# A change to a kernel

A Trainium2 kernel in raw Bass. Each change is traced through the code before it is run; then its result is given, and at the end why.

## The inputs

The reference program's inputs, by name, type and shape:

~~~text
x: float32 [3125, 256]
src: int32 [100000]
dst: int32 [100000]
edge_attr_32: float32 [100000, 32]
edge_type_3: int32 [100000]
L0_gnn_W_layer: float32 [256, 256]
L0_gnn_b_layer: float32 [256]
L0_gnn_w_a1: float32 [1, 256]
L0_gnn_b_a1: float32 [1]
L0_gnn_w_a2: float32 [1, 256]
L0_gnn_b_a2: float32 [1]
L0_ffn_attention_mask: float32 [8, 1, 1, 256]
L0_ffn_wr: float32 [256, 1]
L0_ffn_br: float32 [1]
L0_ffn_w1: float32 [256, 1024]
L0_ffn_b1: float32 [1024]
L0_ffn_w2: float32 [1024, 256]
L0_ffn_b2: float32 [256]
L1_gnn_weights: float32 [3, 3, 256, 256]
L1_gnn_roots: float32 [3, 256, 256]
L1_gnn_biases: float32 [3, 256]
L1_gnn_edge_w: float32 [32, 256]
L1_gnn_edge_b: float32 [256]
L1_ffn_Wr: float32 [256, 8]
L1_ffn_br: float32 [8]
L1_ffn_W1: float32 [8, 256, 512]
L1_ffn_b1: float32 [8, 512]
L1_ffn_W2: float32 [8, 512, 256]
L1_ffn_b2: float32 [8, 256]
L1_ffn_gamma: float32 [256]
L1_ffn_beta: float32 [256]
~~~

## The kernel

This version passes the check below. Parts that the changes do not touch are left out, as marked.

~~~python
import math
from contextlib import ExitStack
import concourse.bass as bass
from concourse import mybir
FP32 = mybir.dt.float32
BF16 = mybir.dt.bfloat16
FP16 = mybir.dt.float16
INT32 = mybir.dt.int32
ALU = mybir.AluOpType
ACT = mybir.ActivationFunctionType
X_AXIS = mybir.AxisListType.X
ds = bass.ds
P = 128
# ... lines 14 to 19 left out
EP, EC = 125, 800
# ... lines 21 to 27 left out
BKT_A, BKT_B = NT, R * NT
def slots_tiles(buckets):
    return -(-((E + buckets * (P - 1)) // P) // 8) * 8
TA, TB = slots_tiles(BKT_A), slots_tiles(BKT_B)
QB = TB // 4
TURN = 8
# ... lines 34 to 39 stand in the diff
RW = 34
MID = N // 2
HC = D + 2
AC = D + 1
def build(nc, t, out):
    ctx = ExitStack()
    with ctx:
# ... lines 47 to 49 left out
        def S(name):
            if name not in sems:
                sems[name] = ctx.enter_context(nc.semaphore(name))
            return sems[name]
        def turns(h):
            return (TB // 4 - h + TURN - 1) // TURN
# ... lines 56 to 59 left out
        def landed_before(l, h):
            return (64 * turns_G(h) if h < 5 else 0) + l * 64 * ((TB // 4 - h + XG - 1) // XG)
        def fed_before(l, h):
            staged = 2 * 16 * (EC // 80) if h >= 4 else 0
            return staged + (0 if l is None else (16 * turns_A(h) if h < 4 else 0) + l * 16 * turns(h))
        def kept_before(l, h):
            return l * 16 * ((TB // 4 - h + EW - 1) // EW)
        def dram(name, shape, dt=FP32):
            return nc.dram_tensor(name, shape, dt, kind="Internal").ap()
        def due(value):
            return not isinstance(value, int) or value > 0
        class Steps:
            def __init__(self, eng, name):
                self.eng, self.name, self.n = eng, name, 0
            def did(self, ins):
                ins.then_inc(S(self.name), 1)
                self.n += 1
            def settle(self):
                self.eng.wait_ge(S(self.name), self.n)
            def run(self, ins):
                self.did(ins)
                self.settle()
        def looped(eng, n, body):
            body(0)
            with eng.Fori(1, n - 1) as i:
                body(i)
            body(n - 1)
# ... lines 87 to 92 left out
        acc_mem = sb("acc_mem", [P, (BKT_B + 1) * AC])
        acc = acc_mem.rearrange("p (w c) -> p w c", c=AC)
        sort_mem = sb("sort_mem", [P, 7 * EC])
        keyA, keyB = (sort_mem[:EP, k * EC // 2:(k + 1) * EC // 2].bitcast(BF16) for k in range(2))
        dstm, segp = (sort_mem[:EP, (1 + k) * EC:(2 + k) * EC] for k in range(2))
        itemB = sort_mem[:EP, 3 * EC:5 * EC].rearrange("p (c e) -> p c e", c=2)
        tileA = sort_mem[:EP, 5 * EC:6 * EC]
        addrB = sort_mem[:, 6 * EC:7 * EC].bitcast(INT32)
        winpA, winpB = sb("winpA", [1, TA // 4], INT32), sb("winpB", [1, TB // 4], INT32)
        z_mem = sb("z_mem", [P, 5500])
        def z(lo, n, dt=FP32):
            assert lo + n <= 5500
# ... lines 105 to 117 left out
        raw = [acc_mem[:EP, k * EC:(k + 1) * EC].bitcast(INT32) for k in range(5)]
        src_i, dst_i, rel_i, hi_i, lo_i = raw
        o = 5 * EC
        cnt = acc_mem[:, o:o + EC]; o += EC
        cum = acc_mem[:, o:o + EC]; o += EC
        zeros = acc_mem[:, o:o + EC]; o += EC
        base_sb = acc_mem[:, o:o + 8 * BKT_B]; o += 8 * BKT_B
        base_r = acc_mem[:, o:o + 8 * BKT_B]; o += 8 * BKT_B
        base_p = [acc_mem[:, o + k * 4 * BKT_B:o + (k + 1) * 4 * BKT_B].bitcast(BF16) for k in range(3)]; o += 12 * BKT_B
        slotf = acc_mem[:EP, o:o + EC]; o += EC
        loA = acc_mem[:EP, o:o + EC // 2].bitcast(FP16); o += EC // 2
        iotaT = acc_mem[:, o:o + TB]; o += TB
        iota_h = acc_mem[:, o:o + TA // 2].bitcast(FP16); o += TA // 2
        winge = acc_mem[:, o:o + TB]; o += TB
        winbc = acc_mem[:, o:o + TB]; o += TB
        fill = acc_mem[:, o:o + 8 * RW]; o += 8 * RW
        kring = acc_mem[:, o:o + 4 * 192].bitcast(BF16).rearrange("p (k c) -> p k c", k=4); o += 4 * 192
        prod = [acc_mem[:EP, o + k * 384:o + (k + 1) * 384] for k in range(2)]; o += 2 * 384
        slotg = acc_mem[:EP, o:o + 40]; o += 40
# ... lines 137 to 142 stand in the diff
        o = NT * D
        attr_in = xnt_mem[:EP, o:o + 2 * 640].rearrange("p (h c f) -> p h c f", h=2, f=F_ATTR); o += 2 * 640
        erec_mem = xnt_mem[:EP, o:o + 40 * RW]; o += 40 * RW
        erec = erec_mem.rearrange("p (h c w) -> p h c w", h=2, c=20)
# ... lines 147 to 149 left out
        slot_i, row_i = (xnt_mem[:EP, o + k * 20:o + (k + 1) * 20].bitcast(INT32) for k in range(2)); o += 40
        assert o <= NT * D + NT * HC
        banks = ctx.enter_context(nc.psum_tensor("banks", [P, 8 * 512], FP32))[:]
        bank = [banks[:, 512 * k:512 * (k + 1)] for k in range(8)]
        proj = banks[:, 0:2048].rearrange("p (k n) -> p k n", k=4)
        o = 0
        recA = xn_mem[:, o:o + 2 * TA].rearrange("p (t c) -> p t c", c=2); o += 2 * TA
        winA = xn_mem[:, o:o + TA]; o += TA
        tone = xn_mem[:EP, o:o + 8 * TA // 2].bitcast(FP16).rearrange("p (h k t) -> p h k t", h=2, k=4)
        vmax = xn_mem[:, o:o + TA]; o += TA
        tbl = xn_mem[:, o:o + 3 * TA].bitcast(BF16).rearrange("p (t c s) -> p t c s", c=2, s=3); o += 3 * TA
        assert o <= NT * D
# ... lines 162 to 168 left out
        gidx = z(3136, 20, INT32).rearrange("p (h k) -> p h k", h=5)
# ... lines 170 to 173 left out
        o = (BKT_A + 1) * AC
        ta1 = acc_mem[:, o:o + TA]; o += TA
        tm = acc_mem[:, o:o + TA]; o += TA
        tx = acc_mem[:, o:o + TA]; o += TA
        ty = acc_mem[:, o:o + TA]; o += TA
        pay = acc_mem[:, o:o + 20 * HC].rearrange("p (h k c) -> p h k c", h=5, k=4); o += 20 * HC
        assert o <= acc_end
        stB = sort_mem[:, 0:80 * RW].rearrange("p (u c w) -> p u c w", u=4, c=20)
        stB_i = sort_mem[:, 80 * RW:80 * RW + 80].bitcast(INT32).rearrange("p (u c) -> p u c", u=4)
        assert 80 * RW + 80 <= 6 * EC
# ... lines 184 to 190 left out
        w_row = acc_mem[:, 0:NP_]
        o = NP_
        w1_sb = acc_mem[:, o:o + 2 * HID].rearrange("p (k f) -> p k f", k=2); o += 2 * HID
        w2_sb = acc_mem[:, o:o + 8 * D].rearrange("p (j d) -> p j d", d=D); o += 8 * D
        hid_sb = acc_mem[:, o:o + 2 * 8 * 512].rearrange("p (h j n) -> p h j n", h=2, j=8); o += 2 * 8 * 512
        seen = acc_mem[:, o:o + NP_ // 2].bitcast(BF16); o += NP_ // 2
        ycol = acc_mem[:, o:o + 2 * D].rearrange("p (h d) -> p h d", h=2); o += 2 * D
        assert o <= acc_end
# ... lines 199 to 209 left out
        rec, reci = ([(m_ if dt == FP32 else m_.bitcast(dt)).rearrange("p (k w) -> p k w", k=4) for m_ in rec_mem]
                     for dt in (FP32, INT32))
        at = z(512, 256).rearrange("p (h n) -> p h n", h=2)
        oneh = z(1024, 1024).rearrange("p (h k s) -> p h k s", h=2, k=4)
        msg = z(2048, 8 * AC).rearrange("p (h k c) -> p h k c", h=2, k=4)
# ... lines 215 to 221 left out
        winB = sort_mem[0:1, 16 * D:16 * D + TB].bitcast(INT32)
# ... lines 223 to 226 left out
        turned = sort_mem[:, 0:8 * D].rearrange("p (h n) -> p h n", h=2)
        flat = sort_mem[:, 8 * D:16 * D].rearrange("p (h m d) -> p h m d", h=2, m=4)
        inv = small[:, 320:395]
        biased = z(5000, D)
# ... lines 231 to 236 stand in the diff
        x_d = dram("x_d", [NP_, D])
        ew_d = dram("ew_d", [P, TB * D])
        x2_d = dram("x2_d", [NP_, D])
        tok_d = dram("tok_d", [1, NP_])
        baseB_d, baseA_d = dram("baseB_d", [3, EC * BKT_B], BF16), dram("baseA_d", [3, EC * BKT_A], BF16)
        SORT_B = dict(nb=BKT_B, T=TB, cols=5, bodies=EC // 20, key=keyB, base_d=baseB_d, winp=winpB, n=0)
        SORT_A = dict(nb=BKT_A, T=TA, cols=10, bodies=EC // 40, key=keyA, base_d=baseA_d, winp=winpA, n=1)
        GROUPS_B, GROUPS_A = EC // 5, EC // 10
        BODIES = EC // 20
        def hot(s, k, q):
            width = s["cols"] * s["nb"]
            return held[:, ds(q * width, width)] if s["n"] else kring[:, k, :width]
# ... lines 249 to 252 left out
        def _(sp):
            for dst, name in ((src_i, "src"), (dst_i, "dst"), (rel_i, "edge_type_3")):
                sp.dma_start(dst, t[name].rearrange("(p c) -> p c", c=EC)).then_inc(S("ids_loaded"), 16)
# ... lines 256 to 260 left out
            for k, name in enumerate(("L0_gnn_b_layer", "L0_gnn_w_a1", "L0_gnn_w_a2")):
                sp.dma_start(vecs[:, k, :], t[name].rearrange("(a d) -> a d", a=1).broadcast_to([P, D]))\
                    .then_inc(S("att_w_loaded"), 16)
            for k, name in enumerate(("L0_gnn_b_a1", "L0_gnn_b_a2")):
# ... lines 265 to 270 stand in the diff
                sp.dma_start(rows8[:, q:q + n, :], fill.rearrange("p (a c) -> p a c", a=1).broadcast_to([P, n, 8 * RW]))\
# ... lines 272 to 277 stand in the diff
                    sp.wait_ge(S(f"landed{h}"), turn * 64 + 64)
                    sp.dma_start(pay_d[:, ds((10 * i + j) * 4 * HC, 4 * HC)],
                                 pay[:, h, :, :].rearrange("p k c -> p (k c)")).then_inc(S(f"kept{h}"), 16)
            looped(sp, TA // 40, keep)
            keep(TA // 40, TA // 4 % 10)
            sp.wait_ge(S("addr_ready"), BODIES)
            for u in range(2):
                sp.wait_ge(S(f"edges_stored{u}"), BODIES // 2 * 16)
            def stage_edges(n):
                for u in range(4):
                    if due(n * 320):
                        sp.wait_ge(S(f"edges_put{u}"), n * 320)
                        sp.sem_inc(S("passed"), 1)
                    i = 4 * n + u
                    sp.dma_start(stB[:EP, u, :, :].rearrange("p c w -> p (c w)"),
                                 edge_d[:, ds(i * 20 * RW, 20 * RW)]).then_inc(S(f"fed{4 + u}"), 16)
                    sp.dma_start(stB_i[:EP, u, :], addrB[:EP, ds(i * 20, 20)]).then_inc(S(f"fed{4 + u}"), 16)
            looped(sp, BODIES // 4, stage_edges)
            for k in range(4):
                sp.dma_start(we[32 * k:32 * k + 32, :], t["L1_gnn_edge_w"]).then_inc(S("edge_w_loaded"), 16)
            sp.dma_start(be_f, t["L1_gnn_edge_b"].rearrange("(a d) -> a d", a=1).broadcast_to([P, D]))\
# ... lines 299 to 307 left out
            sp.dma_start(vecs[:, 0:LAYERS, :], t["L1_gnn_biases"].rearrange("(a l) d -> a l d", a=1).broadcast_to([P, LAYERS, D]))\
# ... lines 309 to 360 left out
            for c in range(2):
                e = sp.value_load(gate[0:1, 62 + c:63 + c].bitcast(INT32), min_val=0, max_val=NE - 1)
                sp.dma_start(w1_sb[:, :, c * FE:(c + 1) * FE],
                             t["L1_ffn_W1"][ds(e, 1), :, :].rearrange("e (k p) f -> p (e k) f", p=P)).then_inc(S("moe_w_loaded"), 16)
                sp.dma_start(w2_sb[:, 4 * c:4 * c + 4, :],
                             t["L1_ffn_W2"][ds(e, 1), :, :].rearrange("e (j p) d -> p (e j) d", p=P)).then_inc(S("moe_w_loaded"), 16)
                sp.dma_start(b1_sb[:, 4 * c:4 * c + 4],
                             t["b1_moe"][ds(e, 1), :, :].rearrange("e p j -> p (e j)")).then_inc(S("moe_w_loaded"), 16)
                sp.dma_start(vecs[:, c, :], t["L1_ffn_b2"][ds(e, 1), :].broadcast_to([P, D])).then_inc(S("moe_w_loaded"), 16)
# ... lines 370 to 381 left out
        def _(pool):
# ... lines 383 to 391 left out
            g.iota(iotaT, pattern=[[1, TB]], base=0, channel_multiplier=0,
# ... lines 393 to 395 left out
            g.memset(zeros, 0.0).then_inc(S("p_const"), 1)
            g.memset(pick, 0.0).then_inc(S("p_const"), 1)
            g.memset(tri_b, 1.0).then_inc(S("p_const"), 1)
            pool.wait_ge(S("p_const"), 10)
            g.memset(pick[:, 79:80], 1.0).then_inc(S("p_const"), 1)
# ... lines 401 to 406 stand in the diff
                    if due(turn * 16):
                        pool.wait_ge(S(f"kept{h}"), turn * 16)
                    if due(Q - 4):
                        pool.wait_ge(S("a2_kept"), Q - 4)
                    pool.wait_ge(S("gidx_staged"), Q + 1)
                    pool.sem_inc(S("passed_pool"), 1)
                    for k in range(4):
                        pool.indirect_dma_start(
                            out=pay[:, h, k, :], out_offset=None, in_=h_d,
                            in_offset=bass.IndirectOffsetOnAxis(ap=gidx[:, h, k:k + 1], axis=0))\
                            .then_inc(S(f"landed{h}"), 16)
            pool.wait_ge(S("h_stored"), 16)
            looped(pool, TA // 40, gather_h)
            gather_h(TA // 40, TA // 4 % 10)
            def scatter_edges(n):
                for u in range(4):
                    pool.wait_ge(S(f"fed{4 + u}"), n * 32 + 32)
                    pool.sem_inc(S("passed_pool"), 1)
                    for k in range(20):
# ... lines 426 to 432 stand in the diff
                    pool.wait_ge(S("x2_ready"), 1)
                    for u in range(4):
                        pool.wait_ge(S(f"edges_put{u}"), BODIES // 4 * 320)
# ... lines 436 to 442 stand in the diff
                    for h in range(quads):
                        Q = TURN * i + h
                        pool.wait_ge(S(f"fed{h}"), fed_before(l, h) + i * 16 + 16)
                        if due(2 * Q - 2 * XG + 2):
                            pool.wait_ge(S("multiplied"), l * 2 * QB + 2 * Q - 2 * XG + 2)
                        pool.sem_inc(S("passed_pool"), 1)
                        for k in range(4):
                            pool.indirect_dma_start(
                                out=xg[h % XG][:, k, :], out_offset=None, in_=x_d,
                                in_offset=bass.IndirectOffsetOnAxis(ap=reci[h][:, k, W_SRC:W_SRC + 1], axis=0))\
                                .then_inc(S(f"landed{h % XG}"), 16)
                looped(pool, TB // 4 // TURN, gather_x)
                gather_x(TB // 4 // TURN, TB // 4 % TURN)
        @block.scalar
        def _(act):
            a = nc.scalar
            attr = t["edge_attr_32"].rearrange("(p e) f -> p (e f)", e=EC)
# ... lines 460 to 463 left out
            def load_attr(i, h):
                if due(i - 1):
                    act.wait_ge(S("attr_hi"), 3 * i - 3)
                    if not isinstance(i, int):
                        act.sem_inc(S("passed"), 1)
                act.dma_start(attr_in[:, h, :, :].rearrange("p c f -> p (c f)"),
                              attr[:, ds(i * 640, 640)]).then_inc(S(f"attr_loaded{h}"), 16)
# ... lines 471 to 477 left out
            def load_rows(i, h):
                if due(4 * i + 2 * h - 2):
                    act.wait_ge(S("ranked"), GROUPS_A + 4 * i + 2 * h - 2)
                rows = baseB_d[:, ds((2 * i + h) * 10 * BKT_B, 10 * BKT_B)].rearrange("s (k c) -> s k c", k=2)
                act.dma_start(kringL[EP:, 2 * h:2 * h + 2, :5 * BKT_B], rows).then_inc(S(f"row{h}"), 16)
            def make_records(i, h, n):
# ... lines 484 to 487 left out
                a.activation(erec[:, h, :, W_SRC].bitcast(INT32), itemB[:, 0, ds(i * 20, 20)].bitcast(INT32), ACT.Copy)\
                    .then_inc(S("attr_hi"), 1)
                a.activation(erec[:, h, :, W_SEG], itemB[:, 1, ds(i * 20, 20)], ACT.Copy).then_inc(S("attr_hi"), 1)
            def store_edges(i, h):
                act.wait_ge(S("attr_hi"), 3 * i + 3)
                if not isinstance(i, int):
                    act.sem_inc(S("passed"), 1)
                act.dma_start(edge_d[:, ds(i * 20 * RW, 20 * RW)],
# ... lines 496 to 499 left out
            act.dma_start(held[EP:, :], baseA_d).then_inc(S("held_rows"), 16)
            sqrt_of_var(1)
            def put_values(Q, h):
                act.wait_ge(S("lo_ready"), Q + 1)
# ... lines 504 to 516 stand in the diff
                if due(turn * 64):
                    act.wait_ge(S(f"landed{h}"), turn * 64)
                act.sem_inc(S("passed"), 1)
                a.activation(gidx[:, h, :], recA[:, ds(Q * 4, 4), 0], ACT.Copy).then_inc(S("act_stepG"), 1)
                a.activation(gseg[:, h, :], recA[:, ds(Q * 4, 4), 1], ACT.Copy).then_inc(S("act_stepG"), 1)
                act.wait_ge(S("act_stepG"), Q * 2 + 2)
                act.sem_inc(S("passed"), 1)
                act.sem_inc(S("gidx_staged"), 1)
            def gather_side(n):
                for u in range(2):
                    i = 2 * n + u
                    first, last = isinstance(i, int) and i == 0, isinstance(i, int) and i == BODIES - 1
# ... lines 529 to 541 left out
            act.wait_ge(S("h_stored"), 16)
# ... lines 543 to 546 left out
            looped(act, BODIES // 2, gather_side)
            stage_quad(5 * BODIES, 0, BODIES)
            stage_quad(5 * BODIES + 1, 1, BODIES)
            store_edges(BODIES - 1, 1)
# ... lines 551 to 564 left out
            def load_pay(Q, h):
                if due(4 * Q - 12):
                    act.wait_ge(S("att_summed"), 4 * Q - 12)
                act.dma_start(pay[:, h, :, :].rearrange("p k c -> p (k c)"),
                              pay_d[:, ds(Q * 4 * HC, 4 * HC)]).then_inc(S(f"fed{h}"), 16)
# ... lines 570 to 618 left out
            for u in range(2):
                act.wait_ge(S(f"edges_stored{u}"), BODIES // 2 * 16)
# ... lines 621 to 625 left out
            act.dma_start(w_row, tok_d.broadcast_to([P, NP_])).then_inc(S("router_row"), 16)
# ... lines 627 to 629 left out
            for l in range(LAYERS):
# ... lines 631 to 682 left out
                act.wait_ge(S("flushed_b"), l * TB + TB)
# ... lines 684 to 687 left out
                def flatten(tt, h):
                    if due(2 * tt - 2):
                        act.wait_ge(S("flat_turned"), l * 2 * NT + 2 * tt - 2)
                    act.sem_inc(S("passed"), 1)
# ... lines 692 to 708 left out
        def _(pe):
# ... lines 710 to 756 left out
            looped(pe, SORT_A["bodies"], rank_A)
# ... lines 758 to 788 left out
            def put_columns(Q, h, first=False, final=False):
                for k in range(4):
                    pe.wait_ge(S("tiles_hot"), 4 * Q + k + 1)
                    pe.wait_ge(S("values_put"), 8 * Q + 2 * k + 2)
                    for v in range(2):
                        for b in range(2):
                            n = min(512, TA - 512 * b)
                            last = m.matmul(bank[2 * v + b][:, :n], lput[:, h, k, v, :], tone[:, h, k, 512 * b:512 * b + n],
                                            start=first and k == 0, stop=final and k == 3)
# ... lines 798 to 808 stand in the diff
                if due(Q - 1):
                    pe.wait_ge(S("v_maxed"), Q - 1)
                for k in range(4):
                    last = m.transpose(bank[h][:, k * P:(k + 1) * P], vsel[:, h, k, :], ident)
# ... lines 813 to 833 left out
            looped(pe, BODIES // 2, gather_side)
            turn_v(5 * BODIES, 0)
            turn_v(5 * BODIES + 1, 1)
# ... lines 837 to 916 left out
            for l in range(LAYERS):
# ... lines 918 to 938 left out
                def sums(Q):
                    pe.wait_ge(S("seg_ready"), l * QB + Q + 1)
                    for k in range(4):
# ... lines 942 to 944 left out
                        if tile >= 3:
                            pe.wait_ge(S("flushed_b"), l * TB + tile - 2)
# ... lines 947 to 964 left out
                pe.wait_ge(S("flushed_b"), l * TB + TB)
# ... lines 966 to 985 left out
                with pe.Fori(1, NT // 2) as i:
# ... lines 987 to 1005 left out
        def _(dve):
# ... lines 1007 to 1009 left out
            st.did(v.tensor_scalar(ident, iota, iota_col, None, ALU.is_equal))
            st.did(v.tensor_scalar(ident_b, iota, iota_col, None, ALU.is_equal))
            st.did(v.tensor_scalar(tri, iota, iota_col, None, ALU.is_gt))
            st.did(v.tensor_copy(iota_h, iotaT[:, :TA]))
            v.tensor_scalar(tri_b[:EP, :], iota[:EP, :], iota_col[:EP], None, ALU.is_gt).then_inc(S("const_ready"), 1)
            dve.wait_ge(S("ids_loaded"), 48)
            v.tensor_single_scalar(hi_i, src_i, 7, ALU.logical_shift_right).then_inc(S("dve_step"), 1); st.n += 1
            v.tensor_single_scalar(lo_i, src_i, 127, ALU.bitwise_and).then_inc(S("dve_step"), 1); st.n += 1
            st.did(v.tensor_copy(itemB[:, 0, :].bitcast(INT32), src_i))
            st.did(v.tensor_scalar(dstm, dst_i, float(-MID), None, ALU.add))
            st.settle()
            st.did(v.tensor_copy(keyA, hi_i))
            st.did(v.tensor_scalar(segp, lo_i, 1.0, None, ALU.add))
            st.settle()
            st.did(v.tensor_single_scalar(hi_i, dst_i, 7, ALU.logical_shift_right))
            st.did(v.tensor_single_scalar(lo_i, dst_i, 127, ALU.bitwise_and))
            st.settle()
# ... lines 1027 to 1033 stand in the diff
                def onehot(k, q):
                    kr = hot(s, k, q)[:EP].rearrange("p (c b) -> p c b", b=nb)
                    io = iota_b[:EP, 0:nb].rearrange("p (a b) -> p a b", a=1).broadcast_to([EP, cols, nb])
                    ky = s["key"][:, ds(q * cols, cols)].rearrange("p (c a) -> p c a", a=1).broadcast_to([EP, cols, nb])
                    return v.tensor_tensor(kr, io, ky, ALU.is_equal)
# ... lines 1039 to 1044 left out
                looped(dve, s["bodies"], count_body)
                half = EC // 2
# ... lines 1047 to 1050 left out
                for b in range(2):
                    dve.wait_ge(S("counts_turned"), n_ * 2 + b + 1)
                    st.did(v.tensor_copy(cnt[:nb, b * half:(b + 1) * half].rearrange("p (g c) -> p c g", c=cols),
                                         bank[2 + b][:nb, :half].rearrange("p (c g) -> p c g", c=cols)))
                st.settle()
                v.tensor_tensor_scan(cum[:nb], cnt[:nb], zeros[:nb], 0.0, ALU.add, ALU.add).then_inc(S("counts_read"), 1)
                dve.wait_ge(S("counts_read"), n_ + 1)
                ti = small[:nb, 2:3].bitcast(INT32)
                st.run(v.tensor_scalar(ti, cum[:nb, EC - 1:EC], 127.0, None, ALU.add))
                st.run(v.tensor_single_scalar(small[:nb, 3:4].bitcast(INT32), ti, 7, ALU.logical_shift_right))
                v.tensor_copy(small[:nb, 1:2], small[:nb, 3:4].bitcast(INT32)).then_inc(S("tiles_ready"), 1)
                dve.wait_ge(S("tilesum"), n_ + 1)
                dve.wait_ge(S("tiles_ready"), n_ + 1)
                st.did(v.tensor_scalar(small[:nb, 4:5], bank[2][:nb, 0:1], 128.0, None, ALU.mult))
# ... lines 1065 to 1068 left out
                if n_:
                    st.run(v.tensor_copy(small[:nb, 6:7], bank[2][:nb, 0:1]))
                    dve.wait_ge(S("winge_ready"), n_ + 1)
                    st.did(v.scalar_tensor_tensor(winhot[:nb, :], iotaT[:nb, :T], small[:nb, 6:7], winge[:nb, :T],
# ... lines 1073 to 1075 left out
                if n1 < 8 * nb:
                    st.did(v.tensor_copy(base_sb[:100, n1:8 * nb], bank[4][:100, n1 - 450:8 * nb - 450]))
# ... lines 1078 to 1085 left out
                dve.sem_inc(S("base_ready"), 1)
                dve.wait_ge(S("win_summed"), n_ + 1)
                w = winbc
                st.did(v.tensor_scalar(w[:, :512], bank[5][:, :], float(nb), None, ALU.min))
                st.run(v.tensor_scalar(w[:, 512:T], bank[6][:, :T - 512], float(nb), None, ALU.min))
                four = w[0:1, :T].rearrange("p (a b) -> p a b", b=4)
                upper = winge[0:1, :T // 4].bitcast(INT32)
                st.did(v.scalar_tensor_tensor(s["winp"], four[:, :, 1], 128.0, four[:, :, 0], ALU.mult, ALU.add))
                st.run(v.scalar_tensor_tensor(upper, four[:, :, 3], 128.0, four[:, :, 2], ALU.mult, ALU.add))
                st.run(v.tensor_single_scalar(upper, upper, 14, ALU.logical_shift_left))
                st.run(v.tensor_tensor(s["winp"], s["winp"], upper, ALU.bitwise_or))
            def rank_A(i):
                for k in range(4):
                    q = i * 4 + k
                    dve.wait_ge(S("ranked"), q + 1)
                    v.tensor_tensor(prod[k % 2][:, :10 * BKT_A], bank[k % 2][:EP, :10 * BKT_A],
                                    hot(SORT_A, k, q)[:EP], ALU.mult).then_inc(S("rank_masked"), 1)
# ... lines 1103 to 1106 left out
                dve.wait_ge(S("rank_summed"), i * 4 + 4)
                v.tensor_scalar(slotf[:, ds(i * 40, 40)], slotg[:, :40], 0.0, None, ALU.add).then_inc(S("slots_kept"), 1)
                dve.wait_ge(S("slots_kept"), i + 1)
            def split_slots():
# ... lines 1111 to 1116 stand in the diff
                for k in range(4):
                    kr = hot_late(k)[:EP].rearrange("p (c b) -> p c b", b=BKT_B)
                    io = iota_b[:EP, 0:BKT_B].rearrange("p (a b) -> p a b", a=1).broadcast_to([EP, 5, BKT_B])
                    ky = keyB[:, ds((i * 4 + k) * 5, 5)].rearrange("p (c a) -> p c a", a=1).broadcast_to([EP, 5, BKT_B])
                    v.tensor_tensor(kr, io, ky, ALU.is_equal).then_inc(S("onehot2"), 1)
            def late_group(i, k):
                q = i * 4 + k
                dve.wait_ge(S("ranked"), GROUPS_A + q + 1)
                v.tensor_tensor(prodL[k % 2][:, :5 * BKT_B], bank[2 + k % 2][:EP, :5 * BKT_B],
                                hot_late(k)[:EP], ALU.mult).then_inc(S("rank_masked"), 1)
# ... lines 1127 to 1130 left out
            def late_address(i):
# ... lines 1132 to 1138 left out
                v.scalar_tensor_tensor(addrB[:EP, ds(i * 20, 20)], row_i, float(TB), slot_i, ALU.mult, ALU.add)\
                    .then_inc(S("addr_ready"), 1)
                dve.wait_ge(S("addr_ready"), i + 1)
            def norm_stats(src, tt):
                st.run(v.bn_stats(stats[:, tt, :], src[:, tt, :]))
                st.did(v.bn_aggr(mv[:, tt, :], stats[:, tt, :]))
            def layer_norm(n, dst, done, src=x_sb, stats_made=False, group=NT, then=None):
                if not stats_made:
                    for tt in range(NT):
                        st.did(v.bn_stats(stats[:, tt, :], src[:, tt, :]))
                    st.settle()
                    for tt in range(NT):
                        st.did(v.bn_aggr(mv[:, tt, :], stats[:, tt, :]))
# ... lines 1152 to 1156 left out
                for t0 in range(0, NT, group):
# ... lines 1158 to 1163 left out
                    dve.sem_inc(S(done), 1)
            count(SORT_B)
            count(SORT_A)
            looped(dve, SORT_A["bodies"], rank_A)
# ... lines 1168 to 1171 left out
            st.did(v.memset(htab[:, :, D:D + 1], 1.0))
# ... lines 1173 to 1184 left out
            for c, dst in ((1, a1), (2, a2)):
                for t0 in range(0, NT, 5):
                    vb = vecs[:, c:c + 1, :].broadcast_to([P, 5, D])
                    st.run(v.tensor_tensor(dots, htab[:, t0:t0 + 5, :D], vb, ALU.mult))
                    st.run(v.tensor_reduce(dst[:, t0:t0 + 5], dots, X_AXIS, ALU.add))
            st.did(v.tensor_scalar(a1, a1, small[:, 320:321], None, ALU.add))
            st.run(v.tensor_scalar(a2, a2, small[:, 321:322], None, ALU.add))
            st.run(v.tensor_reduce(gmin[:, 0:1], a2, X_AXIS, ALU.min, negate=True))
            dve.sem_inc(S("head_step"), 1)
            dve.wait_ge(S("head_pe"), 1)
            st.run(v.tensor_reduce(gmin[0:1, 1:2], bank[7][0:1, 0:P], X_AXIS, ALU.max))
            dve.sem_inc(S("head_step"), 1)
            dve.wait_ge(S("head_pe"), 2)
            st.run(v.tensor_copy(gmin[:, 1:2], bank[7][:, 256:257]))
            st.did(v.tensor_scalar(a1, a1, gmin[:, 1:2], None, ALU.subtract))
            st.run(v.tensor_scalar(htab[:, :, D + 1], a2, gmin[:, 1:2], None, ALU.add))
            dve.sem_inc(S("htab_ready"), 1)
            dve.wait_ge(S("head_pe"), 3)
            st.run(v.tensor_copy(a1t[:BKT_A, :], bank[7][:BKT_A, 0:P]))
            dve.sem_inc(S("head_step"), 1)
            st.run(v.tensor_scalar(winA, winbc[:, :TA], float(BKT_A - 1), None, ALU.min))
            def hot_columns(Q, h):
# ... lines 1207 to 1226 stand in the diff
            for b in range(2):
                n = min(512, TA - 512 * b)
                v.tensor_copy(ta1[:, 512 * b:512 * b + n], bank[6 + b][:, :n]).then_inc(S("head_step"), 1)
            dve.wait_ge(S("head_step"), 5)
            st.did(v.memset(tx[:, 0:1], 0.0))
            st.did(v.memset(ty[:, TA - 1:], 0.0))
            st.did(v.tensor_tensor(tx[:, 1:], winA[:, 1:], winA[:, :TA - 1], ALU.is_equal))
            st.did(v.tensor_tensor(ty[:, :TA - 1], winA[:, 1:], winA[:, :TA - 1], ALU.is_equal))
            st.run(v.memset(acc_mem[:, :(BKT_A + 1) * AC], 0.0))
            dve.wait_ge(S("h_stored"), 16)
            def maxima(Q, h):
                dve.wait_ge(S("v_turned"), Q + 1)
                if not isinstance(Q, int):
                    dve.sem_inc(S("passed"), 1)
                v.tensor_reduce(vmax[:, ds(Q * 4, 4)], bank[h].rearrange("p (k e) -> p k e", k=4), X_AXIS, ALU.max)\
                    .then_inc(S("v_maxed"), 1)
            def select(Q, h, g_, turn):
# ... lines 1244 to 1247 left out
                for k in range(4):
                    last = v.tensor_scalar(vsel[:, h, k, :], iota, gseg[:, g_, k:k + 1], pay[:, g_, k, HC - 1:HC],
                                           ALU.is_equal, ALU.mult)
                last.then_inc(S("v_ready"), 1)
                v.tensor_scalar(recA[:, ds(Q * 4, 4), 0], pay[:, g_, :, HC - 1], 0.0, None, ALU.add).then_inc(S("a2_kept"), 1)
# ... lines 1253 to 1283 left out
            dve.sem_inc(S("tbl_ready"), 1)
# ... lines 1285 to 1293 left out
            def flush(Q, k, wins, bank_, summed, flushed, off):
# ... lines 1295 to 1299 left out
                v.tensor_tensor(a_, a_, bank_[:, :AC], ALU.add).then_inc(flushed, 1)
# ... lines 1301 to 1312 left out
            def logit_sum(Q, h):
                am = amv[:, h, 0:8].rearrange("p (k c) -> p k c", c=2)
                dve.wait_ge(S("am_read"), Q + 1)
                v.tensor_tensor(amv[:, h, 8:12], am[:, :, 0], recA[:, ds(Q * 4, 4), 0], ALU.add).then_inc(S("lin_step"), 1)
# ... lines 1317 to 1368 left out
            dve.sem_inc(S("x1_ready"), 1)
# ... lines 1370 to 1386 left out
            dve.sem_inc(S("router_ready"), 1)
            dve.wait_ge(S("router_pe"), 1)
            st.run(v.tensor_copy(w_turn[:NT, :], bank[7][:NT, :P]))
            dve.sem_inc(S("router_turned"), 1)
            dve.wait_ge(S("router_row"), 16)
            st.run(v.memset(n_gt, 0.0))
            for tt in range(NT):
                w_ = tok_w[:, tt:tt + 1]
                for c, (lo_, n_, op) in enumerate(((0, tt * P, ALU.is_ge), (tt * P, NP_ - tt * P, ALU.is_gt))):
                    if n_:
                        st.run(v.scalar_tensor_tensor(seen[:, :n_], w_row[:, lo_:lo_ + n_], w_, ones[:, 0:1].broadcast_to([P, n_]),
                                                      op, ALU.mult, accum_out=n_gt[:, c, tt:tt + 1]))
                st.run(v.scalar_tensor_tensor(seen[:, :P], w_row[:, tt * P:(tt + 1) * P], w_, low, ALU.is_equal, ALU.mult,
# ... lines 1400 to 1403 left out
                st.run(v.scalar_tensor_tensor(cf, cf, float(TOPK), w_, ALU.is_lt, ALU.mult))
                y = token_tile(0, tt)
                st.run(v.scalar_tensor_tensor(y, y, cf, xn[:, tt, :], ALU.mult, ALU.add))
# ... lines 1407 to 1409 left out
            dve.sem_inc(S("x2_ready"), 1)
            dve.wait_ge(S("edge_w_loaded"), 80)
            st.did(v.memset(one16, 1.0))
# ... lines 1413 to 1416 left out
            row = small[:, 0:1].bitcast(INT32)
# ... lines 1418 to 1420 left out
            for c in range(3):
                st.run(v.tensor_scalar(small[:, 2 + c:3 + c], small[:, 1:2], float(c), None, ALU.is_equal))
            st.run(v.tensor_scalar(wb, wb, small[:, 2:3], None, ALU.mult))
            for c in range(2):
                st.run(v.scalar_tensor_tensor(wb, be_p[c], small[:, 3 + c:4 + c], wb, ALU.mult, ALU.add))
            st.did(v.memset(msg[:, :, :, D:AC], 1.0))
            dve.wait_ge(S("acc_zeroed"), 1)
            for k in range(4):
                st.run(v.tensor_scalar(winB4[:, :, k], winpB, 7 * k, 127, ALU.logical_shift_right, ALU.bitwise_and))
            st.did(v.tensor_scalar(winB, winB, float(AC), None, ALU.mult))
            st.settle()
            dve.sem_inc(S("edge_w_ready"), 1)
            layer_norm(3, xn, "state_ready", stats_made=True, group=5)
            for l in range(LAYERS):
# ... lines 1435 to 1441 stand in the diff
                def compare(Q):
                    h = Q % TURN
                    dve.wait_ge(S(f"fed{h}"), fed_before(l, h) + Q // TURN * 16 + 16)
                    v.tensor_tensor(oneh[:, Q % 2, :, :], iota.rearrange("p (a s) -> p a s", a=1).broadcast_to([P, 4, P]),
                                    rec[h][:, :, W_SEG:W_SEG + 1].broadcast_to([P, 4, P]), ALU.is_equal)\
                        .then_inc(S("seg_ready"), 1)
                def multiply(Q, j):
                    h = Q % XG
                    if j == 0:
                        dve.wait_ge(S(f"landed{h}"), landed_before(l, h) + Q // XG * 64 + 64)
                        if Q > 1:
                            dve.wait_ge(S("summed"), l * TB + 4 * Q - 4)
# ... lines 1454 to 1457 left out
                    v.tensor_tensor(msg[:, Q % 2, 2 * j:2 * j + 2, :D], ew[h][:, 2 * j:2 * j + 2, :],
                                    xg[h][:, 2 * j:2 * j + 2, :], ALU.mult).then_inc(S("multiplied"), 1)
# ... lines 1460 to 1473 left out
                dve.wait_ge(S("flushed_b"), l * TB + TB)
# ... lines 1475 to 1477 left out
                dve.sem_inc(S("inv_ready"), 1)
# ... lines 1479 to 1523 left out
            dve.sem_inc(S("x3_ready"), 1)
# ... lines 1525 to 1530 left out
            dve.sem_inc(S("mean_ready"), 1)
# ... lines 1532 to 1534 left out
            def softmax(dst, n):
                st.run(v.tensor_reduce(G(60, 61), dst, X_AXIS, ALU.max))
                st.run(v.tensor_scalar(dst, dst, G(60, 61), None, ALU.subtract))
                dve.sem_inc(S("gate_exp"), 1)
# ... lines 1539 to 1560 left out
            dve.sem_inc(S("chosen"), 1)
            st.run(v.tensor_tensor(G(40, 41), G(49, 50), G(48, 49), ALU.subtract))
            dve.sem_inc(S("gate_exp"), 1)
# ... lines 1564 to 1567 left out
            dve.sem_inc(S("top_ready"), 1)
# ... lines 1569 to 1576 left out
            dve.sem_inc(S("moe_w_scaled"), 1)
# ... lines 1578 to 1613 left out
~~~

## The check

Each version is built for the chip and then run in the instruction-level simulator with its race detector on. The run must end, and the outputs must be finite and agree with the reference within bounds. A version can fail by a data race, a semaphore race, a deadlock, NaN or inf, wrong values, a read of memory that it has not written, or a refusal by the build. The simulator fills memory that was never written with NaN and refuses most reads of bytes that still belong to an earlier tile.

## Change 1, to the kernel above

~~~diff
--- before.py
+++ after.py
@@ -34,6 +34,8 @@
 XG = 4
 EW = 4
 LAG = 5
+SENT = 240
+PUT = EC - SENT
 assert TB // 4 % TURN == 6
 assert TA // 4 == EC // 4 + 2
 W_SRC, W_SEG = 32, 33
@@ -137,6 +139,9 @@
         pick = acc_mem[:EP, o:o + 80].bitcast(BF16); o += 80
         lone = acc_mem[:EP, o:o + 2 * 256].bitcast(FP16).rearrange("p (h k s) -> p h k s", h=2, k=4); o += 2 * 256
         lput = acc_mem[:EP, o:o + 2 * 512].bitcast(FP16).rearrange("p (h k v s) -> p h k v s", h=2, k=4, v=2); o += 2 * 512
+        sent = acc_mem[:EP, o:o + 2 * SENT].rearrange("p (c v) -> p c v", v=2); o += 2 * SENT
+        sent_at = acc_mem[:EP, o:o + SENT].bitcast(INT32); o += SENT
+        sent_back = acc_mem[:, o:o + 2 * TA].rearrange("p (t c) -> p t c", c=2); o += 2 * TA
         acc_end = (BKT_B + 1) * AC
         assert o <= acc_end, o
         held = xnt_mem[:, 0:BKT_A * EC // 2].bitcast(BF16)
@@ -231,6 +236,7 @@
         gate = small[:, 0:64]
         wr_sb = small[:, 470:486].rearrange("p (k e) -> p k e", k=2)
         recB_d = dram("recB_d", [P * TB, RW])
+        recA_d = dram("recA_d", [P * TA, 2])
         edge_d = dram("edge_d", [EP, EC * RW])
         h_d = dram("h_d", [NP_, HC])
         pay_d = dram("pay_d", [P, TA * HC])
@@ -265,6 +271,9 @@
                 sp.dma_start(small[:, 320 + k:321 + k], t[name].rearrange("(a d) -> a d", a=1).broadcast_to([P, 1]))\
                     .then_inc(S("att_w_loaded"), 16)
             sp.wait_ge(S("fill_ready"), 1)
+            sp.dma_start(recA_d.rearrange("(p a t) c -> p a (t c)", p=P, a=4),
+                         zeros[:, :TA // 2].rearrange("p (a c) -> p a c", a=1).broadcast_to([P, 4, TA // 2]))\
+                .then_inc(S("filled"), 16)
             rows8 = recB_d.rearrange("(p q t) c -> p q (t c)", p=P, t=8)
             for q in range(0, TB // 8, 27):
                 n = min(27, TB // 8 - q)
@@ -272,6 +281,9 @@
                     .then_inc(S("filled"), 16)
             sp.wait_ge(S("htab_ready"), 1)
             sp.dma_start(h_d.rearrange("(t p) c -> p t c", p=P), htab).then_inc(S("h_stored"), 16)
+            sp.wait_ge(S("h_stored"), 16)
+            sp.wait_ge(S("sent_landed"), SENT * 16)
+            sp.dma_start(sent_back, recA_d.rearrange("(p t) c -> p t c", p=P)).then_inc(S("h_stored"), 16)
             def keep(i, quads=10):
                 for j in range(quads):
                     h, turn = j % 5, 2 * i + j // 5
@@ -401,6 +413,14 @@
             g.memset(fill.rearrange("p (t c) -> p t c", c=RW)[:, :, W_SEG:W_SEG + 1], -1.0).then_inc(S("p_const"), 1)
             pool.wait_ge(S("p_const"), 12)
             pool.sem_inc(S("fill_ready"), 1)
+            pool.wait_ge(S("sent_ready"), 1)
+            pool.wait_ge(S("filled"), 16 * (1 + -(-(TB // 8) // 27)))
+            for c in range(SENT):
+                if c >= 40 and c % 20 == 0:
+                    pool.wait_ge(S("sent_landed"), (c - 20) * 16)
+                pool.indirect_dma_start(
+                    out=recA_d, out_offset=bass.IndirectOffsetOnAxis(ap=sent_at[:, c:c + 1], axis=0),
+                    in_=sent[:, c, :], in_offset=None).then_inc(S("sent_landed"), 16)
             def gather_h(i, quads=10):
                 for j in range(quads):
                     h, turn, Q = j % 5, 2 * i + j // 5, 10 * i + j
@@ -426,7 +446,6 @@
                         pool.indirect_dma_start(
                             out=recB_d, out_offset=bass.IndirectOffsetOnAxis(ap=stB_i[:EP, u, k:k + 1], axis=0),
                             in_=stB[:EP, u, k, :], in_offset=None).then_inc(S(f"edges_put{u}"), 16)
-            pool.wait_ge(S("filled"), 16 * (-(-(TB // 8) // 27)))
             looped(pool, BODIES // 4, scatter_edges)
             for l in range(LAYERS):
                 if l == 0:
@@ -436,7 +455,7 @@
                     g.memset(acc_mem, 0.0).then_inc(S("acc_zeroed"), 1)
                 if l:
                     pool.wait_ge(S("flat_ready"), (l - 1) * NT + NT)
-                    g.memset(acc_mem[:, 0:38 * AC], 0.0).then_inc(S("acc_half"), 1)
+                    g.memset(acc_mem[:, 0:38 * AC], 0.0).then_inc(S("acc_zeroed"), 1)
                 pool.wait_ge(S("state_stored"), l * 80 + 80)
                 pool.wait_ge(S("x2_moved"), 16)
                 def gather_x(i, quads=TURN):
@@ -504,13 +523,13 @@
                 if due(4 * Q - 4):
                     act.wait_ge(S("column_put"), 4 * Q - 4)
                 for k in range(4):
-                    c = ds(4 * Q + k, 1)
+                    c = ds(4 * Q + k + SENT, 1)
                     a.activation(lput[:, h, k, 0, :], lone[:, h, k, :], ACT.Copy, scale=dstm[:, c]).then_inc(S("values_put"), 1)
                     a.activation(lput[:, h, k, 1, :], lone[:, h, k, :], ACT.Copy, scale=segp[:, c]).then_inc(S("values_put"), 1)
             def put_pair(i):
                 for h in range(2):
                     put_values(2 * i + h, h)
-            looped(act, EC // 8, put_pair)
+            looped(act, PUT // 8, put_pair)
             def stage_quad(Q, h, turn):
                 if due(Q - 4):
                     act.wait_ge(S("v_ready"), Q - 4)
@@ -798,11 +817,11 @@
                     last.then_inc(S("column_put"), 1)
             put_columns(0, 0, first=True)
             put_columns(1, 1)
-            with pe.Fori(1, EC // 8 - 1) as i:
+            with pe.Fori(1, PUT // 8 - 1) as i:
                 for h in range(2):
                     put_columns(2 * i + h, h)
-            put_columns(EC // 4 - 2, 0)
-            put_columns(EC // 4 - 1, 1, final=True)
+            put_columns(PUT // 4 - 2, 0)
+            put_columns(PUT // 4 - 1, 1, final=True)
             pe.wait_ge(S("recA_made"), 4)
             def turn_v(Q, h):
                 pe.wait_ge(S("v_ready"), Q + 1)
@@ -1027,7 +1046,6 @@
             st.did(v.scalar_tensor_tensor(keyB, rel_i, float(NT), hi_i, ALU.mult, ALU.add))
             st.did(v.tensor_copy(itemB[:, 1, :], lo_i))
             st.settle()
-            dve.sem_inc(S("items_ready"), 1)
             def count(s):
                 nb, cols, n_, T = s["nb"], s["cols"], s["n"], s["T"]
                 before = n_ * GROUPS_B
@@ -1111,6 +1129,10 @@
                 st.run(v.tensor_copy(hi_i, slotf))
                 st.run(v.tensor_single_scalar(lo_i, hi_i, 127, ALU.bitwise_and))
                 st.run(v.tensor_single_scalar(hi_i, hi_i, 7, ALU.logical_shift_right))
+                st.did(v.scalar_tensor_tensor(sent_at, lo_i[:, :SENT], float(TA), hi_i[:, :SENT], ALU.mult, ALU.add))
+                st.did(v.tensor_copy(sent[:, :, 0], dstm[:, :SENT]))
+                st.run(v.tensor_copy(sent[:, :, 1], segp[:, :SENT]))
+                dve.sem_inc(S("sent_ready"), 1)
                 st.did(v.tensor_copy(loA, lo_i))
                 st.run(v.tensor_copy(tileA, hi_i))
             def late_onehots(i):
@@ -1207,20 +1229,22 @@
                 if due(4 * Q - 4):
                     dve.wait_ge(S("column_put"), 4 * Q - 4)
                 v.tensor_tensor(lone[:, h, :, :], iota_b[:EP].rearrange("p (a s) -> p a s", a=1).broadcast_to([EP, 4, P]),
-                                loA[:, ds(4 * Q, 4)].rearrange("p (c a) -> p c a", a=1).broadcast_to([EP, 4, P]),
+                                loA[:, ds(4 * Q + SENT, 4)].rearrange("p (c a) -> p c a", a=1).broadcast_to([EP, 4, P]),
                                 ALU.is_equal).then_inc(S("lo_ready"), 1)
                 for k in range(4):
-                    v.tensor_scalar(tone[:, h, k, :], iota_h[:EP], tileA[:, ds(4 * Q + k, 1)], None, ALU.is_equal)\
+                    v.tensor_scalar(tone[:, h, k, :], iota_h[:EP], tileA[:, ds(4 * Q + k + SENT, 1)], None, ALU.is_equal)\
                         .then_inc(S("tiles_hot"), 1)
             def hot_pair(i):
                 for h in range(2):
                     hot_columns(2 * i + h, h)
-            looped(dve, EC // 8, hot_pair)
-            dve.wait_ge(S("column_put"), EC)
+            looped(dve, PUT // 8, hot_pair)
+            dve.wait_ge(S("column_put"), PUT)
+            dve.wait_ge(S("h_stored"), 32)
             for c, add in ((0, float(MID)), (1, -1.0)):
                 for b in range(2):
                     n = min(512, TA - 512 * b)
-                    v.tensor_scalar(recA[:, 512 * b:512 * b + n, c], bank[2 * c + b][:, :n], add, None, ALU.add)\
+                    v.scalar_tensor_tensor(recA[:, 512 * b:512 * b + n, c], bank[2 * c + b][:, :n], add,
+                                           sent_back[:, 512 * b:512 * b + n, c], ALU.add, ALU.add)\
                         .then_inc(S("recA_made"), 1)
             dve.wait_ge(S("recA_made"), 4)
             dve.wait_ge(S("head_pe"), 4)
@@ -1435,7 +1459,7 @@
                 if l:
                     dve.wait_ge(S("flat_ready"), (l - 1) * NT + NT)
                     st.did(v.memset(acc_mem[:, 38 * AC:], 0.0))
-                    dve.wait_ge(S("acc_half"), l - 1 + 1)
+                    dve.wait_ge(S("acc_zeroed"), l + 1)
                     st.settle()
                 def flush_B(Q, k, wins):
                     flush(Q, k, wins, bank[5 + (4 * Q + k) % 3], S("summed"), S("flushed_b"), l * TB)
~~~

### Trace

1. The diff, in order.
- Constants: SENT=240, PUT=560.
- acc_mem: new `sent`, `sent_at`, `sent_back`. New DRAM tensor `recA_d`.
- SP: zero-fill of `recA_d` on `filled`; a read back into `sent_back` on `h_stored`, behind `sent_landed`.
- Pool: 240 indirect scatters on `sent_landed`; the `filled` wait moves up; `acc_half` becomes `acc_zeroed`.
- ACT, PE, DVE: the column loops shrink from 800 to 560 columns, with indices shifted by SENT.
- DVE: `items_ready` increment removed; `split_slots` writes the send lists and raises `sent_ready`; recA is formed with `scalar_tensor_tensor`; the acc wait becomes l+1.

2. Sizes. `assert TA // 4 == EC // 4 + 2` with TA a multiple of 8 gives TA=808. NT=25 and R=3 fit this (103175//128=806, rounded to 808), and TB is 856, whose 214 quads leave 6 modulo 8. The two 128-row blocks of w1 suggest D=256, so AC=257 and acc_end=76*257=19532 words. The list reaches 12944 after `fill`, 14520 after `slotg`, 16136 after `lput`, then 16616, 16856 and 18472 with the new areas. The assert holds.

3. Do the new areas overlap live views? `ta1` begins at 26*257=6682, `ty` ends at 9914 and `pay` ends at 9914+5160=15074. `sent` begins at 16136. The memset before the attention stage covers words 0 to 6682. None of these meets the new areas. Where kringL and prodL lie is left out.

4. Zero fill. `zeros[:, :TA // 2]` is 404 of 800 words; four copies give 1616 per partition, equal to TA*2. Pool's memset of `zeros` is under `p_const`, and `fill_ready` follows the wait for 12. The source is later cleared by DVE's memset, which follows the wait `h_stored` 32; that in turn follows `sent_landed`, which follows Pool's `filled` wait. TB//8=107 makes 4 fill DMAs, plus 1, so 80 is the full total. Closed.

5. Address and payload. `sent_at` is lo*808+tile, at most 127*808+807=103423, exact in fp32 and inside P*TA=103424 rows. `sent` holds dst-MID and the source row plus 1. `st.run` settles all earlier `did` counts before `dve.sem_inc(S("sent_ready"), 1)`. Pool waits for it. Is the read back in the same layout? `(p t) c -> p t c` matches the address. Yes.

6. Sum in recA. A sent slot has 0 in the bank and dst-MID in `sent_back`; adding MID gives dst. A multiplied slot has 0 in `sent_back`. An empty slot's segment is 0-1+0=-1. The operation has one PSUM tensor and one SBUF tensor, which the Trainium skill's PSUM page allows to VectorE (at most one tensor input from PSUM). The slices are 512 and 296 columns on both sides.

7. Loop counts. PUT//8=70. ACT and DVE run i=0, 1..68, 69. PE runs Q=0, 1, then 2..137, then 138 and 139 with `final`. At Q=139, k=3 the column is 556+3+240=799. The middle trip Q=70 reads columns 520..523, and PE waits `values_put` at 562 for k=0, raised by ACT's same Q. `column_put` grows by 4 per Q and ends at 560=PUT. Start falls on Q=0, k=0 and stop on the last. Balanced.

8. `acc_zeroed`. At l=0 the Pool memset gives 1, and DVE waits for 1 before `edge_w_ready`. At l=1 Pool raises it to 2 after `flat_ready`, and DVE waits for 2. One engine raises it, and each later increment follows work DVE must finish. Closed. `items_ready` has no printed wait; the rest is left out.

9. Could SP, Pool and DVE form a cycle? SP waits for `htab_ready` and then `sent_landed` 3840. Pool needs `sent_ready` and `filled`, both raised without `h_stored`. DVE raises `htab_ready` before the hot columns, and waits for `h_stored` 32 after them. The call of `split_slots` is in left-out lines, but it must precede use of `loA`. No cycle shows.

10. `h_stored` is shared. SP waits for 16 before issuing the second DMA on it, so 16 means the first DMA complete and 32 means both. The other waits for 16 remain meetable by the first alone.

11. `sent_landed`. Pool issues the scatters with 16 each, and the only waits inside are `if c >= 40 and c % 20 == 0: pool.wait_ge(S("sent_landed"), (c - 20) * 16)`. At c=40 forty DMAs, up to 640, may be in flight, and the wait is for 320. At c=60 the wait is 640 with sixty issued; at c=120, 1600 out of 1920; at c=220, 3200 with 3520 issued. Which increments make 320? The Trainium skill's DMA page states that a DMA counts up to 16 engines that finish independently, and that when DMAs in flight share one semaphore a later one's early increments can fill the count. So, as far as the printed waits go, 320 can be met by parts of DMAs 20 to 39 while DMA 5 is not complete. That would be a wait different increments can meet.

12. Does some line order these DMAs? None stands between c=0 and c=39. All are on Pool's queue, and the same page says two DMAs through one engine are not ordered. Every comparable printed wait in the original takes the full total: `edges_put{u}` at n*320 after exactly n*20 scatters on that slot, `landed{h}` at turn*64, `filled` at its sum. SP's explicit `h_stored` 16 in this very change follows the same discipline. The throttle breaks it.

13. Does data depend on that throttle? No: `sent` is never rewritten during the sends, rows are distinct, and SP waits for the full 3840 before reading. Values and memory order stay sound; only the semaphore itself is ambiguous.

14. Weighing. Space, arithmetic, counts and memory order close. The remaining fault is the partial wait on `sent_landed`, reached at c=40 on every schedule. The uncertainty is whether the detector treats Pool's queue as ordered, or reports a wait that guards no data. The forecast is a semaphore race at the first partial wait.

Verdict before the run: it fails with a semaphore race (chance of passing: 40 in 100).

### Result

The version failed with a semaphore race.

~~~text
SemaphoreRace: Pool (I-4051) waits for semaphore $108 sent_landed >= 640, which can be met by Pool (I-3987) (incremented it to 640) and also by Pool (I-4048) (incremented it to 960): on hardware the wait may pass after either.
~~~

## Trying a fix

Step 11 found this fault: Pool's `sent_landed` >= 640 is the wait at c=60. I-3987 is the fortieth scatter (640), I-4048 the sixtieth (960), and nothing orders the last twenty after either that wait or the counted forty. Each throttle wait must count every scatter issued.

~~~diff
--- before.py
+++ after.py
@@ -417,6 +417,6 @@
             pool.wait_ge(S("filled"), 16 * (1 + -(-(TB // 8) // 27)))
             for c in range(SENT):
-                if c >= 40 and c % 20 == 0:
-                    pool.wait_ge(S("sent_landed"), (c - 20) * 16)
+                if c and c % 20 == 0:
+                    pool.wait_ge(S("sent_landed"), c * 16)
                 pool.indirect_dma_start(
                     out=recA_d, out_offset=bass.IndirectOffsetOnAxis(ap=sent_at[:, c:c + 1], axis=0),
~~~

At c=20, 40, up to 220 the wait equals 16 times the scatters issued, so only their full completion meets it, and later scatters are ordered after it. SP's 3840 is still the total of 240. No space, total or start order changes, and no deadlock arises. The remaining risk is a fault this one hid, in the shared `h_stored` or `acc_zeroed`, whose printed increments look ordered, or in left-out lines. Chance of passing: 86 in 100.

The patched version passed the check.

The run confirms that full-count waits on `sent_landed` pass the check; the patched version was not run on a chip. The fault is cured with more order than needed: each set of 20 completes before the next is issued, where the change let two sets overlap. "Each throttle wait must count every scatter issued" holds only on one shared semaphore; sets on alternating semaphores, each waited for in full, would keep the overlap.

## Why change 1 failed

The rule that decides the case comes from the Trainium skill's DMA page: a DMA's sixteen engines finish independently, so a later DMA in flight can fill an earlier one's count. Before the change these columns went through the matmuls, and no such scatters existed; the edge scatters' waits take the full `n * 320`.

On a chip the early pass is real, but the printed code hangs no data on it: `sent` is not rewritten and SP waits for all 3840 before the read back. Harm to data is therefore not expected (not run). Whether the throttle was meant to bound Pool's descriptors, the code does not say.

The trace in hindsight. Step 11 decided it, with step 12 showing that no printed line orders the scatters of the sets in flight. The numbers of space, addresses, loops and fills recount correctly.

Step 14 is false in "a semaphore race at the first partial wait": the message names the wait at c=60, the second one; the first is 320 at c=40. Why 320 was not the one reported, no printed line shows.

The result settles the doubt in step 14: the check does not take Pool's queue as ordering these scatters' increments of `sent_landed`, and it objects though no data depends on the wait. Step 9 rested on the unprinted call of `split_slots`, step 3 left kringL and prodL open, and step 8 left `items_ready` to unseen lines. The patched version keeps those parts and passed.

To carry over. When a change adds a throttle over DMAs in flight, compare each wait with the total already issued on that semaphore: a wait below that total can be ambiguous when nothing orders the remaining DMAs after the counted ones, even when no data depends on it. Sets on separate semaphores, each waited for in full, avoid it.
